# QKV prologue rework (bias and key gate folded into the projection matmuls, q/k normalised in place) and a two-step finish of the expert sum

A Trainium2 kernel in raw Bass, reviewed for correctness before it was run.

## The reference

~~~python
import numpy as np
import jax
import jax.numpy as jnp
def _softmax(x, axis=-1):
    return jax.nn.softmax(x, axis=axis)
def _gelu(x):
    return jax.nn.gelu(x, approximate=True)
def _silu(x):
    return jax.nn.silu(x)
def _sigmoid(x):
    return jax.nn.sigmoid(x)
def _layernorm(x, axis=-1, eps=1e-05):
    m = jnp.mean(x, axis=axis, keepdims=True)
    v = jnp.var(x, axis=axis, keepdims=True)
    return (x - m) / jnp.sqrt(v + eps)
def _scatter_add(tgt, idx, src, axis=0):
    return tgt.at[idx].add(src)
def _segment_sum(src, seg, n):
    return jax.ops.segment_sum(src, seg, n)
kernel_name = 'mk_sandwich_d1_jaxref_r8_2fe901'
def setup_inputs(seed: int=0):
    np.random.seed(seed)
    _w = jnp.asarray
    def _L0_attn_setup():
        import jax, jax.numpy as jnp
        import numpy as np
        DIM = 128
        HEADS = 16
        HEAD_DIM = DIM // HEADS
        THRESH = 0.29514
        SHARP = 15.0
        LN_EPS = 1e-05
        NORM_EPS = 1e-12
        def _l2norm(t):
            n = jnp.sqrt(jnp.sum(t * t, axis=-1, keepdims=True))
            return t / jnp.maximum(n, NORM_EPS)
        key = jax.random.key(seed)
        ks = jax.random.split(key, 8)
        s = 1.0 / np.sqrt(DIM)
        sg = 1.0 / np.sqrt(HEAD_DIM)
        return {'x': jax.random.normal(ks[0], (2, 256, DIM), dtype=jnp.float32), 'Wq': jax.random.uniform(ks[1], (DIM, DIM), jnp.float32, -s, s), 'Wk': jax.random.uniform(ks[2], (DIM, DIM), jnp.float32, -s, s), 'Wv': jax.random.uniform(ks[3], (DIM, DIM), jnp.float32, -s, s), 'gq': jax.random.uniform(ks[4], (HEAD_DIM,), jnp.float32, -sg, sg), 'gk': jax.random.uniform(ks[5], (HEAD_DIM,), jnp.float32, -sg, sg), 'Wo': jax.random.uniform(ks[6], (DIM, DIM), jnp.float32, -s, s), 'bo': jax.random.uniform(ks[7], (DIM,), jnp.float32, -s, s), 'ln_w': jnp.ones((DIM,), jnp.float32), 'ln_b': jnp.zeros((DIM,), jnp.float32)}
    _L0_attn_in = _L0_attn_setup()
    def _L0_ffn_setup():
        import jax, jax.numpy as jnp
        import numpy as np
        B, S, D, F, E, K = (4, 256, 128, 512, 8, 2)
        FS = 128
        LN_EPS = 1e-05
        def _swiglu(x, gu_w, dn_w):
            gate, up = jnp.split(x @ gu_w, 2, axis=-1)
            gate = jnp.clip(gate, -10.0, 10.0)
            return jax.nn.silu(gate) * up @ dn_w
        key = jax.random.key(seed)
        ks = jax.random.split(key, 6)
        s = 0.02
        return {'x': jax.random.normal(ks[0], (B, S, D), jnp.float32), 'ln_gamma': jnp.ones((D,), jnp.float32), 'ln_beta': jnp.zeros((D,), jnp.float32), 'router_w': jax.random.normal(ks[1], (D, E), jnp.float32) * s, 'gate_up_w': jax.random.normal(ks[2], (E, D, 2 * F), jnp.float32) * s, 'down_w': jax.random.normal(ks[3], (E, F, D), jnp.float32) * s, 'shared_gate_up_w': jax.random.normal(ks[4], (D, 2 * FS), jnp.float32) * s, 'shared_down_w': jax.random.normal(ks[5], (FS, D), jnp.float32) * s}
    _L0_ffn_in = _L0_ffn_setup()
    _d = {'L0_attn_x': _L0_attn_in['x'], 'L0_attn_Wq': _L0_attn_in['Wq'], 'L0_attn_Wk': _L0_attn_in['Wk'], 'L0_attn_Wv': _L0_attn_in['Wv'], 'L0_attn_gq': _L0_attn_in['gq'], 'L0_attn_gk': _L0_attn_in['gk'], 'L0_attn_Wo': _L0_attn_in['Wo'], 'L0_attn_bo': _L0_attn_in['bo'], 'L0_attn_ln_w': _L0_attn_in['ln_w'], 'L0_attn_ln_b': _L0_attn_in['ln_b'], 'L0_ffn_ln_gamma': _L0_ffn_in['ln_gamma'], 'L0_ffn_ln_beta': _L0_ffn_in['ln_beta'], 'L0_ffn_router_w': _L0_ffn_in['router_w'], 'L0_ffn_gate_up_w': _L0_ffn_in['gate_up_w'], 'L0_ffn_down_w': _L0_ffn_in['down_w'], 'L0_ffn_shared_gate_up_w': _L0_ffn_in['shared_gate_up_w'], 'L0_ffn_shared_down_w': _L0_ffn_in['shared_down_w']}
    _x0 = _d['L0_attn_x']
    _d['L0_attn_x'] = jax.random.normal(jax.random.fold_in(jax.random.key(seed), 1), (1, 2048, 128), dtype=_x0.dtype)
    del _x0
    return _d
def reference(L0_attn_x, L0_attn_Wq, L0_attn_Wk, L0_attn_Wv, L0_attn_gq, L0_attn_gk, L0_attn_Wo, L0_attn_bo, L0_attn_ln_w, L0_attn_ln_b, L0_ffn_ln_gamma, L0_ffn_ln_beta, L0_ffn_router_w, L0_ffn_gate_up_w, L0_ffn_down_w, L0_ffn_shared_gate_up_w, L0_ffn_shared_down_w):
    def _L0_attn_ref(x, Wq, Wk, Wv, gq, gk, Wo, bo, ln_w, ln_b):
        import jax, jax.numpy as jnp
        import numpy as np
        DIM = 128
        HEADS = 16
        HEAD_DIM = DIM // HEADS
        THRESH = 0.29514
        SHARP = 15.0
        LN_EPS = 1e-05
        NORM_EPS = 1e-12
        def _l2norm(t):
            n = jnp.sqrt(jnp.sum(t * t, axis=-1, keepdims=True))
            return t / jnp.maximum(n, NORM_EPS)
        B, T, D = x.shape
        mu = jnp.mean(x, axis=-1, keepdims=True)
        var = jnp.mean((x - mu) ** 2, axis=-1, keepdims=True)
        x_norm = (x - mu) / jnp.sqrt(var + LN_EPS) * ln_w + ln_b
        def split_heads(t):
            return t.reshape(B, T, HEADS, HEAD_DIM).transpose(0, 2, 1, 3)
        q = _l2norm(split_heads(x_norm @ Wq))
        k = _l2norm(split_heads(x_norm @ Wk))
        v = split_heads(x @ Wv)
        align = jnp.einsum('bhtd,bhsd->bhts', q, k)
        resonance = jax.nn.sigmoid((align - THRESH) * SHARP)
        gate_q = jnp.einsum('bhtd,d->bht', q, gq)
        gate_k = jnp.einsum('bhsd,d->bhs', k, gk)
        modulation = resonance * gate_q[..., :, None] * gate_k[..., None, :]
        collapse = jnp.einsum('bhts,bhsd->bhtd', modulation, v)
        collapse = collapse.transpose(0, 2, 1, 3).reshape(B, T, D)
        return collapse @ Wo + bo
    def _L0_ffn_ref(x, ln_gamma, ln_beta, router_w, gate_up_w, down_w, shared_gate_up_w, shared_down_w):
        import jax, jax.numpy as jnp
        import numpy as np
        B, S, D, F, E, K = (4, 256, 128, 512, 8, 2)
        FS = 128
        LN_EPS = 1e-05
        def _swiglu(x, gu_w, dn_w):
            gate, up = jnp.split(x @ gu_w, 2, axis=-1)
            gate = jnp.clip(gate, -10.0, 10.0)
            return jax.nn.silu(gate) * up @ dn_w
        b, s, d = x.shape
        xf = x.reshape(-1, d)
        mu = jnp.mean(xf, axis=-1, keepdims=True)
        var = jnp.var(xf, axis=-1, keepdims=True)
        xn = (xf - mu) * jax.lax.rsqrt(var + LN_EPS) * ln_gamma + ln_beta
        logits = xn @ router_w
        probs = jax.nn.softmax(logits, axis=-1)
        topv, topi = jax.lax.top_k(probs, K)
        topv = topv / jnp.sum(topv, axis=-1, keepdims=True)
        comb = jnp.sum(jax.nn.one_hot(topi, E, dtype=xn.dtype) * topv[..., None], axis=1)
        out = jnp.zeros_like(xf)
        for e in range(E):
            out = out + comb[:, e:e + 1] * _swiglu(xn, gate_up_w[e], down_w[e])
        out = out + _swiglu(xn, shared_gate_up_w, shared_down_w)
        return out.reshape(b, s, d)
    x = L0_attn_x
    x = x + _layernorm(_L0_attn_ref(_layernorm(x, axis=-1), L0_attn_Wq, L0_attn_Wk, L0_attn_Wv, L0_attn_gq, L0_attn_gk, L0_attn_Wo, L0_attn_bo, L0_attn_ln_w, L0_attn_ln_b), axis=-1)
    x = x + _layernorm(_L0_ffn_ref(_layernorm(x, axis=-1), L0_ffn_ln_gamma, L0_ffn_ln_beta, L0_ffn_router_w, L0_ffn_gate_up_w, L0_ffn_down_w, L0_ffn_shared_gate_up_w, L0_ffn_shared_down_w), axis=-1)
    return x
_drawn_inputs = setup_inputs
def setup_inputs(seed=0):
    import zlib
    import numpy as np
    out = dict(_drawn_inputs(seed))
    spreads = {'L0_attn_ln_w': (1.0, 0.2),
     'L0_attn_ln_b': (0.0, 0.1),
     'L0_ffn_ln_gamma': (1.0, 0.2),
     'L0_ffn_ln_beta': (0.0, 0.1)}
    factors = {}
    for name, (base, spread) in spreads.items():
        noise = np.random.default_rng([zlib.crc32(name.encode()), seed]).standard_normal(out[name].shape)
        drawn = base * np.exp(spread * noise) if base else spread * noise
        out[name] = jnp.asarray(drawn.astype(out[name].dtype))
    for name, factor in factors.items():
        out[name] = (out[name] * factor).astype(out[name].dtype)
    return out
~~~

## The kernel before

This version passed the check below.

Parts that the change does not touch are left out, as marked.

~~~python
from contextlib import ExitStack
import concourse.bass as bass
from concourse import mybir
P = 128
T = 2048
D = 128
H = 16
HD = D // H
SLOTS = 4
G = 4
NG = H // G
TB = 512
SUB = TB // P
NB = T // TB
ST = T // P
E = 8
F = 512
FC = F // P
NT = 15
NU = NT + 1
WE = 2 * F + FC * D
GS, DS = 3, 5
ROUNDS = NG * ST
LAG = 3
THRESH, SHARP, EPS, NORM_EPS = 0.29514, 15.0, 1e-5, 1e-12
QK_SCALE = 64.0
RSQRT_MAGIC = 1597463007.0
# ... lines 28 to 33 left out
ALU = mybir.AluOpType
ACT = mybir.ActivationFunctionType
AX_X = mybir.AxisListType.X
LOW_SLOT, HIGH_AGAIN, LOW_AGAIN = (1, 2), (2, 1), (3, 3)
C_ID, C_MA, C_MB, C_IO = 0, P, 2 * P, 3 * P
C_FULL, C_UPTO, C_TILE = C_IO + E, C_IO + E + SUB, C_IO + E + SUB + E * E
V_LNW, V_LNB, V_GAM, V_BET, V_GQ, V_GK, V_BO = 0, 1, 2, 3, 4, 5, 5 + HD
V_GROW, V_BROW = V_BO + D, V_BO + 2 * D
NCONST, NVEC = C_TILE + NT, 5 + HD + 3 * D
K_IDENT, K_UNDER, K_ONES = 0, P, 2 * P
S_X, S_W, S_D, S_HI, S_LO, S_SIG, S_PROD, S_OUT, S_GAM, S_BET, S_RX = range(11)
X_TOP, HID_BITS = 14, 22
OUT_ROUND, TURN_ROUND, ROUTE_ROUND, RANK_ROUND, SHARED_ROUND, FINISH_ROUND = 1, 7, 8, 10, 13, 17
FIRST_UNIT, LAST_UNIT = 20, 57
PROJECT_ROUND = LAST_UNIT + LAG + 1
MAX_ROUND, BOUND_ROUND, SCALE_ROUND, SPLIT_ROUND = 17, 26, 29, 33
PROLOGUE = [("tokens", 0), ("project", 0), ("tokens", 1), ("square", 0), ("project", 1), ("high", 0),
            ("square", 1), ("turn", 0), ("tokens", 2), ("rounds", 1), ("high", 1), ("project", 2),
            ("square", 2), ("turn", 1), ("tokens", 3), ("rounds", 1), ("high", 2), ("project", 3), ("rounds", 1),
            ("square", 3), ("turn", 2), ("rounds", 2), ("high", 3), ("rounds", 3), ("turn", 3)]
WIDE_FROM, WIDE_TO = 9, 60
def score_pair(n):
    return (n - 2 * WIDE_FROM) % 3 if 2 * WIDE_FROM <= n < 2 * WIDE_TO else n % 2
# ... lines 57 to 62 left out
def build(nc, x, wqkv, vecs, consts, ident16, wo, router, gu, down, out):
    ctx = ExitStack()
    with ctx:
        def sb(name, shape, dt=F32):
            return ctx.enter_context(nc.sbuf_tensor(name, shape, dt))
        def sem(name):
            return ctx.enter_context(nc.semaphore(name))
# ... lines 70 to 146 left out
        res = sb("res", [P, 2, G, TB])
        NQK = 2 * SUB * H
        with ExitStack() as pro_ctx:
            def scratch(name, shape, dt=F32):
                return pro_ctx.enter_context(nc.sbuf_tensor(name, shape, dt))
            x_sb = scratch("x_sb", [P, ST, D])
            w_qkv = scratch("w_qkv", [P, 3 * D])
            lnb_all = scratch("lnb_all", [P, P])
            b_qk = scratch("b_qk", [P, 2 * D])
            ssq = scratch("ssq", [P, NQK])
            rn = scratch("rn", [P, NQK])
            rn_t = scratch("rn_t", [P, NQK])
            gk_prod = scratch("gk_prod", [P, SUB * H, HD])
            gk_s = scratch("gk_s", [P, SUB * H])
            pwork = scratch("pwork", [P, 12 * TB])
        hT = pwork[:, 0:TB]
        raw = [m.rearrange("p (s n) -> p s n", s=SUB)
               for m in (pwork[:, TB:4 * TB], coll[:, 0:3, :].rearrange("p g t -> p (g t)"))]
        q_out = y_tok[:].rearrange("p n s d -> p (n s d)").bitcast(F16).rearrange("p (g t) -> p g t", g=NG)
        qk = pwork[:, 4 * TB:6 * TB].rearrange("p (w n) -> p w n", w=2)
        sq = pwork[:, 6 * TB:8 * TB].rearrange("p (n d) -> p n d", d=HD)
        split = pwork[:, 8 * TB:12 * TB].bitcast(F16).rearrange(
            "p (w n s d) -> p w n s d", w=2, s=SLOTS, d=HD)
        q_dram = nc.dram_tensor("q_dram", (NB, P, NG, TB), F16).ap()
        gu_dram = nc.dram_tensor("gu_dram", (E, P, 4 * F), F16).ap()
        dn_dram = nc.dram_tensor("dn_dram", (E, P, 2 * FC * D), F16).ap()
        bound_dram = nc.dram_tensor("bound_dram", (P * 3,), F32).ap()
        xs_dram = nc.dram_tensor("xs_dram", (NT * P, 2 * D), F16).ap()
        ys_dram = nc.dram_tensor("ys_dram", (NT * P, D), F32).ap()
        S = ctx.enter_context(nc.psum_tensor("S", [P, G, TB], F32))
        AV = ctx.enter_context(nc.psum_tensor("AV", [P, TB], F32))
        GB = ctx.enter_context(nc.psum_tensor("GB", [P, TB], F32))
        UO = ctx.enter_context(nc.psum_tensor("UO", [P, 2, TB], F32))
        UB, OB = UO[:, 0, :], UO[:, 1, :]
        ident = const_sb[:, C_ID:C_ID + P]
        iota = const_sb[:, C_IO:C_IO + E]
        def col(n):
            return vec_sb[:, n:n + 1]
        in_x = sem("in_x")
# ... lines 186 to 209 left out
        gu_loaded = [sem(f"gu_loaded{n}") for n in range(GS)]
        dn_loaded = [sem(f"dn_loaded{n}") for n in range(DS)]
        y_ready = sem("y_ready")
        y_saved = sem("y_saved")
        y_gathered = sem("y_gathered")
        setup = sem("setup")
        bias_mm = sem("bias_mm")
        pro = sem("pro")
        h_ready = sem("h_ready")
        hT_mm = sem("hT_mm")
        hT_ready = sem("hT_ready")
        qkv_mm = sem("qkv_mm")
        raw_ready = sem("raw_ready")
        qk_ready = sem("qk_ready")
        sq_ready = sem("sq_ready")
        unit_ready = sem("unit_ready")
        hi_ready = sem("hi_ready")
        lo_ready = sem("lo_ready")
        repeated = sem("repeated")
        vg_ready = sem("vg_ready")
        qk_tr = sem("qk_tr")
        qk_copied = sem("qk_copied")
# ... lines 232 to 292 left out
        class Steps:
            def __init__(self, eng, s, base):
                self.eng, self.s, self.base, self.n = eng, s, base, 0
            def count(self, ins):
                self.n += 1
                ins.then_inc(self.s, 1)
            def after(self, n):
                self.eng.wait_ge(self.s, self.base + n)
            def __call__(self, ins, alone=False):
                self.count(ins)
                self.eng.wait_ge(self.s, self.base + self.n)
                if alone:
                    self.eng.memset(pause[:], 0.0)
        def wait(eng, s, value):
            if not isinstance(value, int) or value > 0:
                eng.wait_ge(s, value)
        block = ctx.enter_context(nc.Block())
        @block.sync
        def _(sp):
            sp.dma_start(x_sb[:, 0:SUB, :], x[:, 0:SUB, :]).then_inc(in_x, 16)
            sp.dma_start(w_qkv[:], wqkv).then_inc(in_qkv, 16)
            for dst, src in ((wo_sb, wo), (rw_sb, router)):
                sp.dma_start(dst[:], src).then_inc(in_w, 16)
            sp.dma_start(x_sb[:, SUB:ST, :], x[:, SUB:ST, :]).then_inc(in_xs, 16)
            for e in range(E + 1):
                sp.dma_start(gu_in(e), gu[:, e * 2 * F:e * 2 * F + (2 * F if e < E else 2 * P)]).then_inc(in_weights[e // 3], 16)
# ... lines 319 to 328 left out
            def residual(i):
                wait(sp, out_ready, i - 2)
                sp.dma_start(x1[i % 2], x[:, (i - 1) * SUB:i * SUB, :]).then_inc(in_x1, 16)
            def save_weights(e):
# ... lines 333 to 346 left out
            def load_tiles(i, n):
                t0, t1 = ((0, 2), (2, 8), (8, NT))[n]
                if n == 0:
                    sp.wait_ge(scattered, i * 2 * SUB * 16)
                    wait(sp, tile_mm, (i - 1) * NT)
                sp.dma_start(xg[:, t0:t1, :], xs_dram[t0 * P:t1 * P, :].rearrange("(n p) d -> p n d", p=P)).then_inc(tiles_in[n], 16)
            def save_y(i, t):
                if t == 0:
                    wait(sp, y_gathered, (i - 1) * 2 * SUB * 16)
                sp.wait_ge(y_ready, (i - 1) * NU + t + 2)
                sp.dma_start(ys_dram[t * P:(t + 1) * P, :], y_out[:, t, :]).then_inc(y_saved, 16)
# ... lines 358 to 405 left out
        def _(pool):
            nc.gpsimd.memset(gu_ring[:].rearrange("p n d -> p (n d)")[:, 0:NT * 2 * D], 0.0).then_inc(cleared, 1)
            for b in range(NB):
                for done, src, dst in ((hi_ready, (0, 0), HIGH_AGAIN), (lo_ready, LOW_SLOT, LOW_AGAIN)):
                    for w in (0, 1):
                        pool.wait_ge(done, b * 2 + w + 1)
                        nc.gpsimd.tensor_scalar(split[:, w, :, dst[w], :], split[:, w, :, src[w], :], 1.0, 0.0,
                                                ALU.mult, ALU.add).then_inc(repeated, 1)
            def scatter(i):
                pool.wait_ge(slot_ready, i)
# ... lines 416 to 418 left out
                for n in range(3):
                    wait(pool, tiles_in[n], (i - 1) * 16)
                for n in (0, 1):
                    for j in range(SUB):
# ... lines 423 to 425 left out
            def gather(i):
                pool.wait_ge(y_saved, i * NT * 16)
                if i == 1:
                    pool.wait_ge(q_saved, NB * 16)
                wait(pool, out_ready, i - 1)
                for n in (0, 1):
                    for j in range(SUB):
                        nc.gpsimd.indirect_dma_start(
                            y_tok[:, n, j, :], None, ys_dram,
                            bass.IndirectOffsetOnAxis(ap=slot[:, i % 2, n * SUB + j:n * SUB + j + 1], axis=0)).then_inc(y_gathered, 16)
            for i in range(1, NB + 1):
                if i > 1:
# ... lines 438 to 448 left out
        def _(act):
            for dst, src in ((const_sb, consts), (vec_sb, vecs), (id16, ident16)):
                act.dma_start(dst[:], src).then_inc(in_const, 16)
            act.wait_ge(setup, 1)
            nc.scalar.activation(twt[:, 0, 0, 0:1], sig_bias[:], ACT.Sigmoid).then_inc(act_warm, 1)
            def transposed(b):
                act.wait_ge(hT_mm, b + 1)
                wait(act, qkv_mm, b * SUB)
                nc.scalar.activation(hT, UB, ACT.Copy).then_inc(hT_ready, 1)
            def project(b):
                if b >= 2:
                    act.wait_ge(vg_ready, b - 1)
                for j in range(SUB):
                    act.wait_ge(qkv_mm, b * SUB + j + 1)
                    nc.scalar.activation(raw[b % 2][:, j, :], (GB, OB)[j % 2][:, 0:3 * D], ACT.Copy).then_inc(raw_ready, 1)
            def square(b):
                act.wait_ge(qk_ready, b * SUB + SUB)
                nc.scalar.activation(sq, qk.rearrange("p w n -> p (w n)").rearrange("p (n d) -> p n d", d=HD),
                                     ACT.Square).then_inc(sq_ready, 1)
            def high_parts(b):
                act.wait_ge(unit_ready, b + 1)
                for w in (0, 1):
                    nc.scalar.activation(split[:, w, :, 0, :], qk[:, w, :].rearrange("p (n d) -> p n d", d=HD),
                                         ACT.Copy).then_inc(hi_ready, 1)
            def turn(b):
                for n in range(4):
                    if n == 0 and b >= 2:
                        act.wait_ge(q_saved, b * 16)
                    act.wait_ge(qk_tr, b * 4 + n + 1)
                    nc.scalar.activation(*turned_bank(b, n), ACT.Copy).then_inc(qk_copied, 1)
            def silu(i, c):
                n = (i - 1) * NU + c
                act.wait_ge(gate_clipped, n + 1)
                if c >= 2:
                    act.wait_ge(hid_ready, n - 1)
                nc.scalar.activation(sg[c % 2], gate_c[c % 2], ACT.Sigmoid, scale=scale(S_SIG)).then_inc(sg_ready, 1)
            def tile_copied(i, t):
                act.wait_ge(tile_mm, (i - 1) * NT + t + 1)
                if t >= 3:
                    act.wait_ge(up_mm, (i - 1) * NU + t - 1)
                nc.scalar.activation(xT[:, t % 3, :], tile_bank(i, t), ACT.Copy).then_inc(tile_turned, 1)
            def hidden_high(i, c):
                n = (i - 1) * NU + c
                act.wait_ge(hid_ready, n + 1)
                if c >= LAG:
                    act.wait_ge(down_mm, n - LAG + 1)
                nc.scalar.activation(hid_hi[:, c % LAG], hid[c % 2], ACT.Copy).then_inc(hid_high, 1)
            def top_weights(i):
                act.wait_ge(diff_ready, i)
                nc.scalar.activation(twt[:, i % 2, 0, :], tdiff[:], ACT.Sigmoid, scale=-1.0).then_inc(twt_ready, 1)
                nc.scalar.activation(twt[:, i % 2, 1, :], tdiff[:], ACT.Sigmoid).then_inc(twt_ready, 1)
            def sigmoids(i, k):
                for half in (0, 1):
                    act.wait_ge(score_mm, i * 2 * ROUNDS + 2 * k + half + 1)
                    nc.scalar.activation(
                        res[:, k % 2, 2 * half:2 * half + 2, :].rearrange("p h t -> p (h t)"),
# ... lines 505 to 529 left out
            for u in range(NU + 1):
                if u < NU:
                    silu(NB, u)
                for t in turned_with(u):
                    tile_copied(NB, t)
                if u > 0:
                    hidden_high(NB, u - 1)
        @block.tensor
        def _(pe):
            pe.wait_ge(setup, 3)
            pe.wait_ge(in_qkv, 16)
            pe.wait_ge(in_const, 3 * 16)
            nc.tensor.matmul(GB[:, 0:2 * D], lnb_all[:], w_qkv[:, 0:2 * D], start=True, stop=True).then_inc(bias_mm, 1)
            def turn_hidden(b, turned):
                pe.wait_ge(h_ready, b * SUB + SUB)
                wait(pe, qk_copied, 4 * turned)
                wait(pe, hT_ready, b)
                for j in range(SUB):
                    mm = nc.tensor.transpose(UB[:, j * P:(j + 1) * P], tok[:, j, :], ident)
                mm.then_inc(hT_mm, 1)
            def project_qkv(b, turned):
                pe.wait_ge(hT_ready, b + 1)
                if b == 0:
                    pe.wait_ge(setup, 5)
                wait(pe, qk_copied, 4 * turned)
                for j in range(SUB):
                    wait(pe, raw_ready, max(b * SUB + j - 1, 0))
                    nc.tensor.matmul((GB, OB)[j % 2][:, 0:3 * D], hT[:, j * P:(j + 1) * P], w_qkv[:],
                                     start=True, stop=True).then_inc(qkv_mm, 1)
            def turn_qk(b, projected, tokens):
                pe.wait_ge(raw_ready, projected * SUB)
                pe.wait_ge(hT_ready, tokens)
                pe.wait_ge(hi_ready, b * 2 + 2)
                for n in range(4):
                    pe.wait_ge(lo_ready, b * 2 + n // 2 + 1)
                    pe.wait_ge(repeated, b * 4 + n // 2 + 3)
                    if n >= 2:
                        pe.wait_ge(qk_copied, b * 4 + n - 1)
                    bank = (UB, OB)[n % 2][:].bitcast(F16)
                    for gg in (0, 1):
                        for j in range(SUB):
# ... lines 571 to 575 left out
            def scores(i, k):
# ... lines 577 to 581 left out
                for j in range(G):
                    if j % 2 == 0:
                        wait(pe, sig_done, scores_before(2 * (i * ROUNDS + k) + j // 2))
                        if (i, k, j) == (0, WIDE_FROM, 0):
                            pe.wait_ge(qk_copied, 4 * NB)
# ... lines 587 to 591 left out
            def values(i, k):
                g, s = k // ST, k % ST
                if s == 0:
                    wait(pe, coll_ready, i * NG + g)
                if i == 0:
                    pe.wait_ge(vg_ready, s // SUB + 1)
                for j in range(G):
                    if j % 2 == 0:
                        pe.wait_ge(sig_done, i * 2 * ROUNDS + 2 * k + j // 2 + 1)
                    mm = nc.tensor.matmul(AV[32 * j:32 * j + HD, :], vg[:, s, G * g + j, :], res[:, k % 2, j, :],
                                          start=s == 0, stop=s == ST - 1)
                mm.then_inc(av_mm, 1)
            def gate_rows(i, g, before):
                pe.wait_ge(*before)
                if i == 0 and g == 0:
                    pe.wait_ge(setup, 8)
                nc.tensor.matmul(GB[:], gm_a[:], qT[:, g, :], start=True, stop=False)
                nc.tensor.matmul(GB[:], gm_b[:], qT[:, g, :], start=False, stop=True).then_inc(gateb_mm, 1)
            def project_first(i, g, bank_reader):
                if g == 0:
                    pe.wait_ge(*bank_reader)
                    if i == 0:
# ... lines 614 to 644 left out
            def turn_tile(i, t):
# ... lines 646 to 653 left out
                mm.then_inc(tile_mm, 1)
            def three_passes(bank, w_hi, w_lo, v_hi, v_lo, first=True, last=True):
                for n, (w, v) in enumerate(((w_hi, v_hi), (w_hi, v_lo), (w_lo, v_hi))):
                    mm = nc.tensor.matmul(bank, w, v, start=first and n == 0, stop=last and n == 2)
                return mm
            def expand(bank, u, m, w):
                if u == 0:
                    g = gu_shared[:].rearrange("p (h w n) -> p h w n", h=2, w=2)
# ... lines 662 to 778 left out
        def _(dve):
            v = nc.vector
            v.memset(sig_bias[:], -SHARP * THRESH).then_inc(setup, 1)
            v.memset(AV[:], 0.0).then_inc(setup, 1)
            v.memset(pause[:], 0.0).then_inc(out_saved, 16)
            s_var, s_t, s_fac = (small[:, n, :] for n in range(3))
            def stats(link, src, first=0, count=SUB):
                for j in range(count):
                    ins = v.bn_stats(bst[:, j, :], src(j))
# ... lines 788 to 791 left out
                aggregate(link, first, count)
            def aggregate(link, first=0, count=SUB):
                for j in range(count):
                    ins = v.bn_aggr(mv[:, first + j, :], bst[:, j, :])
                    if j < count - 1:
                        link.count(ins)
                    else:
                        link(ins)
            def variance(link, out, j0, j1, second):
                e = (1.0 + EPS, EPS * EPS) if second else (1.0, EPS)
                link(v.tensor_scalar(out, mv[:, j0:j1, 1], *e, ALU.mult, ALU.add))
            link = Steps(dve, pro, 0)
            def norms(j0, j1):
                stats(link, lambda j: x_sb[:, j0 + j, :], j0, j1 - j0)
                for n in (0, 1):
                    variance(link, var12[:, n, j0:j1], j0, j1, n)
                rsqrt(link, var12[:, :, j0:j1], fac12[:, :, j0:j1], fac_t[:, :, j0:j1])
                if j0 == 0:
                    dve.wait_ge(in_const, 3 * 16)
                    v.tensor_copy(lnb_all[:], col(V_LNB).to_broadcast([P, P])).then_inc(setup, 1)
                link(v.tensor_tensor(fac2[:, j0:j1], fac12[:, 0, j0:j1], var12[:, 0, j0:j1], ALU.mult))
                link(v.tensor_tensor(fac2[:, j0:j1], fac2[:, j0:j1], fac12[:, 1, j0:j1], ALU.mult))
            def tokens(b):
                wait(dve, hT_mm, b)
                for j in range(b * SUB, (b + 1) * SUB):
                    v.tensor_scalar(tok[:, j % SUB, :], x_sb[:, j, :], mv[:, j, 0:1], fac12[:, 0, j:j + 1],
                                    ALU.subtract, ALU.mult).then_inc(h_ready, 1)
            def set_up():
                dve.wait_ge(bias_mm, 1)
                v.tensor_copy(b_qk[:], GB[:, 0:2 * D]).then_inc(setup, 1)
                v.tensor_scalar(w_qkv[:, 0:2 * D], w_qkv[:, 0:2 * D], col(V_LNW), None, ALU.mult).then_inc(setup, 1)
            def gate_weights():
                v.tensor_copy(gq16[:, 0:1], col(V_GQ)).then_inc(setup, 1)
                dve.wait_ge(setup, 6)
                link(v.tensor_tensor(gq_parts[:, 0:1], col(V_GQ), gq16[:, 0:1], ALU.subtract))
                link(v.tensor_copy(gq16[:, 1:2], gq_parts[:, 0:1]))
                link(v.tensor_tensor(gq_parts[:, 1:2], gq_parts[:, 0:1], gq16[:, 1:2], ALU.subtract))
                link(v.tensor_copy(gq16[:, 2:3], gq_parts[:, 1:2]))
                link(v.tensor_copy(gq_parts[:, 2:5], gq16[:, 0:3]))
                link(v.tensor_scalar(gm_t[:], const_sb[:, C_MA:C_MA + P], gq_parts[:, 2:3], None, ALU.mult))
                v.scalar_tensor_tensor(out=gm_a[:], in0=const_sb[:, C_MB:C_MB + P], scalar=gq_parts[:, 3:4], in1=gm_t[:],
                                       op0=ALU.mult, op1=ALU.add).then_inc(setup, 1)
                v.tensor_scalar(gm_b[:], const_sb[:, C_MA:C_MA + P], gq_parts[:, 4:5], None, ALU.mult).then_inc(setup, 1)
            unit_k = qk[:, 1, :].rearrange("p (n d) -> p n d", d=HD)
            unit_q = qk[:, 0, :].rearrange("p (n d) -> p n d", d=HD)
            def unit(b):
                wait(dve, hi_ready, b * 2)
                wait(dve, lo_ready, b * 2)
                for j in range(SUB):
                    dve.wait_ge(raw_ready, b * SUB + j + 1)
                    v.scalar_tensor_tensor(
                        out=qk[:, :, j * D:(j + 1) * D], in0=raw[b % 2][:, j, 0:2 * D].rearrange("p (w n) -> p w n", w=2),
                        scalar=fac2[:, b * SUB + j:b * SUB + j + 1], in1=b_qk[:].rearrange("p (w n) -> p w n", w=2),
                        op0=ALU.mult, op1=ALU.add).then_inc(qk_ready, 1)
                dve.wait_ge(qk_ready, b * SUB + SUB)
                gk = vec_sb[:, V_GK:V_GK + HD].unsqueeze(1).to_broadcast([P, SUB * H, HD])
                link(v.tensor_tensor(gk_prod[:], unit_k, gk, ALU.mult))
                link(v.tensor_reduce(gk_s[:], gk_prod[:], AX_X, ALU.add))
                if 0 < b < NB - 1:
                    tokens(b + 1)
                dve.wait_ge(sq_ready, b + 1)
                link(v.tensor_reduce(ssq[:], sq, AX_X, ALU.add))
                link(v.tensor_scalar(ssq[:], ssq[:], NORM_EPS * NORM_EPS, None, ALU.max))
                rsqrt(link, ssq[:], rn[:], rn_t[:])
                link.count(v.tensor_tensor(gk_s[:], gk_s[:], rn[:, NQK // 2:NQK], ALU.mult))
                link(v.tensor_scalar(rn_t[:], rn[:], QK_SCALE, None, ALU.mult))
                both = qk.rearrange("p w n -> p (w n)").rearrange("p (n d) -> p n d", d=HD)
                v.tensor_tensor(both, both, rn_t[:].unsqueeze(2).to_broadcast([P, NQK, HD]), ALU.mult).then_inc(unit_ready, 1)
            def gated_values(b):
                v.tensor_tensor(vg[:, b * SUB:(b + 1) * SUB, :, :],
                                raw[b % 2][:, :, 2 * D:3 * D].rearrange("p s (h d) -> p s h d", d=HD),
                                gk_s[:].rearrange("p (s h) -> p s h", s=SUB).unsqueeze(3).to_broadcast([P, SUB, H, HD]),
                                ALU.mult).then_inc(vg_ready, 1)
            def low_parts(b):
                for w, of in ((0, unit_q), (1, unit_k)):
                    dve.wait_ge(hi_ready, b * 2 + w + 1)
                    v.tensor_tensor(split[:, w, :, LOW_SLOT[w], :], of, split[:, w, :, 0, :], ALU.subtract).then_inc(lo_ready, 1)
            dve.wait_ge(in_x, 16)
            norms(0, SUB)
            tokens(0)
            set_up()
            dve.wait_ge(in_xs, 16)
            norms(SUB, ST)
            tokens(1)
            for b in range(NB):
                unit(b)
# ... lines 878 to 884 left out
            def collapse(i, g):
                dve.wait_ge(av_mm, i * ROUNDS + (g + 1) * ST)
                dve.wait_ge(gateb_copied, i * NG + g + 1)
                if g == 0:
                    wait(dve, proj_mm, i)
                v.tensor_tensor(coll[:, g, :], AV[:], gate_q[:], ALU.mult).then_inc(coll_ready, 1)
            def attention_out(i, link):
                dve.wait_ge(proj_mm, i)
# ... lines 893 to 922 left out
            def expert_in(i):
                dve.wait_ge(n2_mm, i)
                v.tensor_scalar(xnT, UB, scale(S_GAM), scale(S_BET), ALU.mult, ALU.add).then_inc(xn_ready, 1)
            def shared_in(i):
                dve.wait_ge(xn_ready, i * 3 - 2)
                v.tensor_copy(xn_hi[:], xnT).then_inc(xn_ready, 1)
                dve.wait_ge(xn_ready, i * 3 - 1)
                v.tensor_tensor(xn_lo[:], xnT, xn_hi[:], ALU.subtract).then_inc(xn_ready, 1)
            def rows_scaled(i, link):
                rows = [grow[:, n, :].unsqueeze(1).to_broadcast([P, SUB, D]) for n in (0, 1)]
                link(v.tensor_tensor(xa, tok[:], rows[0], ALU.mult))
                link(v.tensor_tensor(xa, xa, rows[1], ALU.add))
            def rows_split(i):
                wait(dve, scattered, (i - 1) * 2 * SUB * 16)
                v.tensor_copy(xrow[:, :, 0:D], xa).then_inc(row_ready, 1)
                dve.wait_ge(row_ready, i * 2 - 1)
                v.tensor_tensor(xrow[:, :, D:2 * D], xa, xrow[:, :, 0:D], ALU.subtract).then_inc(row_ready, 1)
            def choose(i, link):
                dve.wait_ge(router_mm, i)
                link(v.tensor_copy(logit[:], OB[:, 0:SUB * E].rearrange("p (s e) -> p s e", s=SUB)), alone=True)
                for j in range(SUB):
# ... lines 944 to 946 left out
                    else:
                        link(ins)
                v.tensor_tensor(tdiff[:], top[:, :, 1], top[:, :, 0], ALU.subtract).then_inc(diff_ready, 1)
                for j in range(SUB):
                    ins = v.max_index(topi[:, j, :], top[:, j, :], logit[:, j, :])
# ... lines 952 to 956 left out
                for n in (0, 1):
                    link(v.tensor_tensor(hot[:, n], iota.unsqueeze(1).to_broadcast([P, SUB, E]),
                                         topf[:, :, n:n + 1].to_broadcast([P, SUB, E]), ALU.is_equal))
                v.tensor_tensor(mask[:], hot[:, 0], hot[:, 1], ALU.add).then_inc(mask_ready, 1)
            def places(i, link):
                dve.wait_ge(rank_mm, i)
# ... lines 963 to 993 left out
            def hidden_low(i, u):
# ... lines 995 to 1000 left out
                dve.wait_ge(hid_high, n + 1)
                v.tensor_tensor(hid_lo[:, u % LAG], hid[u % 2], hid_hi[:, u % LAG], ALU.subtract).then_inc(hid_split, 1)
            def tile_copied(i, t):
                dve.wait_ge(tile_mm, (i - 1) * NT + max(t + 1, 2))
# ... lines 1005 to 1007 left out
            def outputs(i, u):
# ... lines 1009 to 1012 left out
                if u == 1:
                    wait(dve, y_saved, (i - 1) * NT * 16)
                v.tensor_scalar(y_out[:, u - 1, :], y_bank(i, u), scale(S_OUT), None, ALU.mult).then_inc(y_ready, 1)
            def drain(i, n):
# ... lines 1017 to 1065 left out
            def split_weights(e):
# ... lines 1067 to 1075 left out
                for s, to, src in ((S_W, gu_to, gu_in(e)), (S_D, dn_to, down_in(e))):
                    w = to.shape[1] // 2
                    link.count(v.tensor_scalar(to[:, 0:w], src, scale(s), None, ALU.mult))
                    hi.append(link.n)
                for n, (s, to, src) in enumerate(((S_W, gu_to, gu_in(e)), (S_D, dn_to, down_in(e)))):
                    w = to.shape[1] // 2
                    link.after(hi[n])
                    ins = v.scalar_tensor_tensor(out=to[:, w:2 * w], in0=src, scalar=scale(s), in1=to[:, 0:w],
                                                 op0=ALU.mult, op1=ALU.subtract)
                    if n == 0:
                        link.count(ins)
                    else:
                        ins.then_inc(weights_split, 1)
            def finish(i, link):
                dve.wait_ge(y_gathered, i * 2 * SUB * 16)
                for n in (0, 1):
                    for j in range(SUB):
                        link.count(v.scalar_tensor_tensor(out=acc[:, j, :], in0=y_tok[:, n, j, :], scalar=twt[:, i % 2, n, j:j + 1],
                                                          in1=acc[:, j, :], op0=ALU.mult, op1=ALU.add))
                    link.after(link.n)
                stats(link, lambda j: acc[:, j, :])
                variance(link, s_var, 0, SUB, False)
                rsqrt(link, s_var, s_fac, s_t)
                for j in range(SUB):
                    link.count(v.tensor_scalar(acc[:, j, :], acc[:, j, :], mv[:, j, 0:1], s_fac[:, j:j + 1],
                                               ALU.subtract, ALU.mult))
                link.after(link.n)
                dve.wait_ge(out_saved, i * 16)
                v.tensor_tensor(result, acc, x1[i % 2], ALU.add).then_inc(out_ready, 1)
            def gates(i, g):
                dve.wait_ge(gateb_mm, i * NG + g + 1)
                wait(dve, coll_ready, i * NG + g)
                v.tensor_scalar(gate_q[:], GB[:], 1.0 / QK_SCALE, None, ALU.mult).then_inc(gateb_copied, 1)
            def rounds(i, experts):
                for k in range(ROUNDS):
                    if experts:
                        if k == OUT_ROUND:
                            attention_out(i, link)
                        if k == TURN_ROUND:
                            expert_in(i)
                        if k == ROUTE_ROUND:
                            choose(i, link)
                            rows_scaled(i, link)
                        if k == RANK_ROUND:
                            places(i, link)
                            rows_split(i)
                            shared_in(i)
                        if k == FINISH_ROUND and i > 1:
                            finish(i - 1, link)
                        for u in range(NU):
                            for part in (0, 1, 2):
                                if unit_round(u, part) == k:
                                    unit_part(i, u, part)
                        if LAST_UNIT < k <= LAST_UNIT + LAG:
# ... lines 1130 to 1146 left out
            for i in range(1, NB):
                rounds(i, True)
            collapse(NB - 1, NG - 1)
            attention_out(NB, link)
            expert_in(NB)
            choose(NB, link)
            rows_scaled(NB, link)
            places(NB, link)
            rows_split(NB)
            shared_in(NB)
            finish(NB - 1, link)
            for u in range(NU):
                for part in (0, 2, 1) if u == 0 else (0, 1, 2):
                    unit_part(NB, u, part)
            for n in range(LAG):
                drain(NB, n)
            finish(NB, link)
def _layout(inputs):
    import numpy as np
    a = {k[3:]: np.asarray(v) for k, v in inputs.items()}
    f = np.float32
    rows = np.arange(P)
    same_head = rows[:, None] // 32 == rows[None, :] // 32
    first = (rows[:, None] % 32) < 16
    consts = np.concatenate([np.eye(P), same_head & first, same_head & ~first,
                             np.broadcast_to(np.arange(E), (P, E)), np.broadcast_to(P * np.arange(SUB), (P, SUB)),
                             np.broadcast_to(np.tri(E).reshape(1, -1), (P, E * E)),
                             np.broadcast_to(np.arange(NT), (P, NT))], axis=1).astype(f)
    half = np.concatenate([np.eye(P), np.triu(np.ones((P, P)), 1), np.ones((P, P))], axis=1).astype(np.float16)
    gq = np.tile(a["attn_gq"], P // HD)[:, None]
    gk = np.broadcast_to(a["attn_gk"], (P, HD))
    bo = np.broadcast_to(a["attn_bo"], (P, D))
    vecs = np.concatenate([a["attn_ln_w"][:, None], a["attn_ln_b"][:, None], a["ffn_ln_gamma"][:, None],
                           a["ffn_ln_beta"][:, None], gq, gk, bo] + [
                               np.broadcast_to(a[n], (P, D)) for n in ("ffn_ln_gamma", "ffn_ln_beta")], axis=1)
    wo = np.zeros((G, 32, NG, D), f)
    wo[:, :HD] = a["attn_Wo"].reshape(NG, G, HD, D).transpose(1, 2, 0, 3)
    gu = np.concatenate([a["ffn_gate_up_w"].transpose(1, 0, 2).reshape(D, E * 2 * F), a["ffn_shared_gate_up_w"]], axis=1)
    down = np.concatenate([a["ffn_down_w"].reshape(E * FC, P, D), a["ffn_shared_down_w"][None]]).transpose(1, 0, 2)
    down = down.reshape(P, (E * FC + 1) * D)
    return {
        "x": a["attn_x"].reshape(ST, P, D).transpose(1, 0, 2),
        "wqkv": np.concatenate([a["attn_Wq"], a["attn_Wk"], a["attn_Wv"]], axis=1),
        "vecs": vecs, "consts": consts, "ident16": half,
        "wo": wo.reshape(P, NG, D), "router": a["ffn_router_w"], "gu": gu, "down": down,
    }
def kernel(**inputs):
    import numpy as _np
    import concourse.bacc as _bacc
    from concourse import mybir as _mybir
    from concourse.bass_utils import run_bass_kernel_spmd as _run
    nc = _bacc.Bacc("TRN2", target_bir_lowering=False, num_devices=1)
    arrays, args = {}, []
    for name, a in _layout(inputs).items():
        a = _np.ascontiguousarray(a)
        arrays[f"in_{name}"] = a
        args.append(nc.dram_tensor(f"in_{name}", a.shape, _mybir.dt.from_np(a.dtype), kind="ExternalInput").ap())
    args.append(nc.dram_tensor("out_0", (P, ST, D), _mybir.dt.float32, kind="ExternalOutput").ap())
# ... lines 1205 to 1209 left out
~~~

## The change

The layer-norm bias, the weight scaling and the per-head key gate move into the projection. Each token tile takes an accumulating pair of matmuls for q, k and 16 gate columns, plus one matmul for v, so the separate `qk` buffer and its DVE pass disappear. Tokens now carry the combined factor of both layer norms, and `fac2` converts v back through the key gate. The end of each expert block is split into `sum_up` and `finish`, run three rounds apart, so the DVE work is spread more evenly.

~~~diff
--- before.py
+++ after.py
@@ -15,8 +15,9 @@
 ST = T // P
 E = 8
 F = 512
 FC = F // P
+NQKV = 3 * D + H
 NT = 15
 NU = NT + 1
 WE = 2 * F + FC * D
 GS, DS = 3, 5
@@ -42,13 +43,14 @@
 NCONST, NVEC = C_TILE + NT, 5 + HD + 3 * D
 K_IDENT, K_UNDER, K_ONES = 0, P, 2 * P
 S_X, S_W, S_D, S_HI, S_LO, S_SIG, S_PROD, S_OUT, S_GAM, S_BET, S_RX = range(11)
 X_TOP, HID_BITS = 14, 22
-OUT_ROUND, TURN_ROUND, ROUTE_ROUND, RANK_ROUND, SHARED_ROUND, FINISH_ROUND = 1, 7, 8, 10, 13, 17
+OUT_ROUND, TURN_ROUND, ROUTE_ROUND, RANK_ROUND, SHARED_ROUND = 1, 7, 8, 10, 13
+SUM_ROUND, FINISH_ROUND = 14, 17
 FIRST_UNIT, LAST_UNIT = 20, 57
 PROJECT_ROUND = LAST_UNIT + LAG + 1
 MAX_ROUND, BOUND_ROUND, SCALE_ROUND, SPLIT_ROUND = 17, 26, 29, 33
-PROLOGUE = [("tokens", 0), ("project", 0), ("tokens", 1), ("square", 0), ("project", 1), ("high", 0),
+PROLOGUE = [("tokens", 0), ("project", 0), ("square", 0), ("tokens", 1), ("project", 1), ("high", 0),
             ("square", 1), ("turn", 0), ("tokens", 2), ("rounds", 1), ("high", 1), ("project", 2),
             ("square", 2), ("turn", 1), ("tokens", 3), ("rounds", 1), ("high", 2), ("project", 3), ("rounds", 1),
             ("square", 3), ("turn", 2), ("rounds", 2), ("high", 3), ("rounds", 3), ("turn", 3)]
 WIDE_FROM, WIDE_TO = 9, 60
@@ -149,22 +151,22 @@
         with ExitStack() as pro_ctx:
             def scratch(name, shape, dt=F32):
                 return pro_ctx.enter_context(nc.sbuf_tensor(name, shape, dt))
             x_sb = scratch("x_sb", [P, ST, D])
-            w_qkv = scratch("w_qkv", [P, 3 * D])
+            w_qkv = scratch("w_qkv", [P, NQKV])
+            w_scaled = scratch("w_scaled", [P, 2 * D + H])
             lnb_all = scratch("lnb_all", [P, P])
-            b_qk = scratch("b_qk", [P, 2 * D])
             ssq = scratch("ssq", [P, NQK])
             rn = scratch("rn", [P, NQK])
             rn_t = scratch("rn_t", [P, NQK])
-            gk_prod = scratch("gk_prod", [P, SUB * H, HD])
+            gk_prod = scratch("gk_prod", [P, H, HD])
             gk_s = scratch("gk_s", [P, SUB * H])
             pwork = scratch("pwork", [P, 12 * TB])
         hT = pwork[:, 0:TB]
         raw = [m.rearrange("p (s n) -> p s n", s=SUB)
-               for m in (pwork[:, TB:4 * TB], coll[:, 0:3, :].rearrange("p g t -> p (g t)"))]
+               for m in (pwork[:, TB:TB + SUB * NQKV], coll[:].rearrange("p g t -> p (g t)")[:, 0:SUB * NQKV])]
+        heads = [m[:, :, 0:2 * D].rearrange("p s (n d) -> p s n d", d=HD) for m in raw]
         q_out = y_tok[:].rearrange("p n s d -> p (n s d)").bitcast(F16).rearrange("p (g t) -> p g t", g=NG)
-        qk = pwork[:, 4 * TB:6 * TB].rearrange("p (w n) -> p w n", w=2)
         sq = pwork[:, 6 * TB:8 * TB].rearrange("p (n d) -> p n d", d=HD)
         split = pwork[:, 8 * TB:12 * TB].bitcast(F16).rearrange(
             "p (w n s d) -> p w n s d", w=2, s=SLOTS, d=HD)
         q_dram = nc.dram_tensor("q_dram", (NB, P, NG, TB), F16).ap()
@@ -212,16 +214,14 @@
         y_ready = sem("y_ready")
         y_saved = sem("y_saved")
         y_gathered = sem("y_gathered")
         setup = sem("setup")
-        bias_mm = sem("bias_mm")
         pro = sem("pro")
         h_ready = sem("h_ready")
         hT_mm = sem("hT_mm")
         hT_ready = sem("hT_ready")
         qkv_mm = sem("qkv_mm")
         raw_ready = sem("raw_ready")
-        qk_ready = sem("qk_ready")
         sq_ready = sem("sq_ready")
         unit_ready = sem("unit_ready")
         hi_ready = sem("hi_ready")
         lo_ready = sem("lo_ready")
@@ -456,21 +456,20 @@
                 wait(act, qkv_mm, b * SUB)
                 nc.scalar.activation(hT, UB, ACT.Copy).then_inc(hT_ready, 1)
             def project(b):
                 if b >= 2:
-                    act.wait_ge(vg_ready, b - 1)
+                    act.wait_ge(lo_ready, 2 * b - 2)
                 for j in range(SUB):
                     act.wait_ge(qkv_mm, b * SUB + j + 1)
-                    nc.scalar.activation(raw[b % 2][:, j, :], (GB, OB)[j % 2][:, 0:3 * D], ACT.Copy).then_inc(raw_ready, 1)
+                    nc.scalar.activation(raw[b % 2][:, j, :], (GB, OB)[j % 2][:, 0:NQKV], ACT.Copy).then_inc(raw_ready, 1)
             def square(b):
-                act.wait_ge(qk_ready, b * SUB + SUB)
-                nc.scalar.activation(sq, qk.rearrange("p w n -> p (w n)").rearrange("p (n d) -> p n d", d=HD),
-                                     ACT.Square).then_inc(sq_ready, 1)
+                act.wait_ge(raw_ready, b * SUB + SUB)
+                nc.scalar.activation(sq.rearrange("p (s n) d -> p s n d", s=SUB), heads[b % 2], ACT.Square).then_inc(sq_ready, 1)
             def high_parts(b):
                 act.wait_ge(unit_ready, b + 1)
                 for w in (0, 1):
-                    nc.scalar.activation(split[:, w, :, 0, :], qk[:, w, :].rearrange("p (n d) -> p n d", d=HD),
-                                         ACT.Copy).then_inc(hi_ready, 1)
+                    nc.scalar.activation(split[:, w, :, 0, :].rearrange("p (s h) d -> p s h d", s=SUB),
+                                         heads[b % 2][:, :, w * H:(w + 1) * H, :], ACT.Copy).then_inc(hi_ready, 1)
             def turn(b):
                 for n in range(4):
                     if n == 0 and b >= 2:
                         act.wait_ge(q_saved, b * 16)
@@ -535,12 +534,10 @@
                 if u > 0:
                     hidden_high(NB, u - 1)
         @block.tensor
         def _(pe):
-            pe.wait_ge(setup, 3)
             pe.wait_ge(in_qkv, 16)
             pe.wait_ge(in_const, 3 * 16)
-            nc.tensor.matmul(GB[:, 0:2 * D], lnb_all[:], w_qkv[:, 0:2 * D], start=True, stop=True).then_inc(bias_mm, 1)
             def turn_hidden(b, turned):
                 pe.wait_ge(h_ready, b * SUB + SUB)
                 wait(pe, qk_copied, 4 * turned)
                 wait(pe, hT_ready, b)
@@ -549,14 +546,16 @@
                 mm.then_inc(hT_mm, 1)
             def project_qkv(b, turned):
                 pe.wait_ge(hT_ready, b + 1)
                 if b == 0:
-                    pe.wait_ge(setup, 5)
+                    pe.wait_ge(setup, 4)
                 wait(pe, qk_copied, 4 * turned)
                 for j in range(SUB):
                     wait(pe, raw_ready, max(b * SUB + j - 1, 0))
-                    nc.tensor.matmul((GB, OB)[j % 2][:, 0:3 * D], hT[:, j * P:(j + 1) * P], w_qkv[:],
-                                     start=True, stop=True).then_inc(qkv_mm, 1)
+                    bank, h, n = (GB, OB)[j % 2], hT[:, j * P:(j + 1) * P], 2 * D + H
+                    nc.tensor.matmul(bank[:, 0:n], lnb_all[:], w_qkv[:, 0:n], start=True, stop=False)
+                    nc.tensor.matmul(bank[:, 0:n], h, w_scaled[:], start=False, stop=True)
+                    nc.tensor.matmul(bank[:, n:NQKV], h, w_qkv[:, n:NQKV], start=True, stop=True).then_inc(qkv_mm, 1)
             def turn_qk(b, projected, tokens):
                 pe.wait_ge(raw_ready, projected * SUB)
                 pe.wait_ge(hT_ready, tokens)
                 pe.wait_ge(hi_ready, b * 2 + 2)
@@ -603,9 +602,9 @@
                 mm.then_inc(av_mm, 1)
             def gate_rows(i, g, before):
                 pe.wait_ge(*before)
                 if i == 0 and g == 0:
-                    pe.wait_ge(setup, 8)
+                    pe.wait_ge(setup, 7)
                 nc.tensor.matmul(GB[:], gm_a[:], qT[:, g, :], start=True, stop=False)
                 nc.tensor.matmul(GB[:], gm_b[:], qT[:, g, :], start=False, stop=True).then_inc(gateb_mm, 1)
             def project_first(i, g, bank_reader):
                 if g == 0:
@@ -808,22 +807,24 @@
                 rsqrt(link, var12[:, :, j0:j1], fac12[:, :, j0:j1], fac_t[:, :, j0:j1])
                 if j0 == 0:
                     dve.wait_ge(in_const, 3 * 16)
                     v.tensor_copy(lnb_all[:], col(V_LNB).to_broadcast([P, P])).then_inc(setup, 1)
-                link(v.tensor_tensor(fac2[:, j0:j1], fac12[:, 0, j0:j1], var12[:, 0, j0:j1], ALU.mult))
-                link(v.tensor_tensor(fac2[:, j0:j1], fac2[:, j0:j1], fac12[:, 1, j0:j1], ALU.mult))
+                link(v.tensor_tensor(fac2[:, j0:j1], fac12[:, 1, j0:j1], var12[:, 1, j0:j1], ALU.mult))
+                link(v.tensor_tensor(fac2[:, j0:j1], fac2[:, j0:j1], fac12[:, 0, j0:j1], ALU.mult))
             def tokens(b):
                 wait(dve, hT_mm, b)
                 for j in range(b * SUB, (b + 1) * SUB):
-                    v.tensor_scalar(tok[:, j % SUB, :], x_sb[:, j, :], mv[:, j, 0:1], fac12[:, 0, j:j + 1],
+                    v.tensor_scalar(tok[:, j % SUB, :], x_sb[:, j, :], mv[:, j, 0:1], fac12[:, 1, j:j + 1],
                                     ALU.subtract, ALU.mult).then_inc(h_ready, 1)
             def set_up():
-                dve.wait_ge(bias_mm, 1)
-                v.tensor_copy(b_qk[:], GB[:, 0:2 * D]).then_inc(setup, 1)
-                v.tensor_scalar(w_qkv[:, 0:2 * D], w_qkv[:, 0:2 * D], col(V_LNW), None, ALU.mult).then_inc(setup, 1)
+                dve.wait_ge(in_qkv, 16)
+                gk = vec_sb[:, V_GK:V_GK + HD].unsqueeze(1).to_broadcast([P, H, HD])
+                link(v.tensor_tensor(gk_prod[:], w_qkv[:, D:2 * D].rearrange("p (h d) -> p h d", d=HD), gk, ALU.mult))
+                link(v.tensor_reduce(w_qkv[:, 2 * D:2 * D + H], gk_prod[:], AX_X, ALU.add))
+                v.tensor_scalar(w_scaled[:], w_qkv[:, 0:2 * D + H], col(V_LNW), None, ALU.mult).then_inc(setup, 1)
             def gate_weights():
                 v.tensor_copy(gq16[:, 0:1], col(V_GQ)).then_inc(setup, 1)
-                dve.wait_ge(setup, 6)
+                dve.wait_ge(setup, 5)
                 link(v.tensor_tensor(gq_parts[:, 0:1], col(V_GQ), gq16[:, 0:1], ALU.subtract))
                 link(v.tensor_copy(gq16[:, 1:2], gq_parts[:, 0:1]))
                 link(v.tensor_tensor(gq_parts[:, 1:2], gq_parts[:, 0:1], gq16[:, 1:2], ALU.subtract))
                 link(v.tensor_copy(gq16[:, 2:3], gq_parts[:, 1:2]))
@@ -831,42 +832,32 @@
                 link(v.tensor_scalar(gm_t[:], const_sb[:, C_MA:C_MA + P], gq_parts[:, 2:3], None, ALU.mult))
                 v.scalar_tensor_tensor(out=gm_a[:], in0=const_sb[:, C_MB:C_MB + P], scalar=gq_parts[:, 3:4], in1=gm_t[:],
                                        op0=ALU.mult, op1=ALU.add).then_inc(setup, 1)
                 v.tensor_scalar(gm_b[:], const_sb[:, C_MA:C_MA + P], gq_parts[:, 4:5], None, ALU.mult).then_inc(setup, 1)
-            unit_k = qk[:, 1, :].rearrange("p (n d) -> p n d", d=HD)
-            unit_q = qk[:, 0, :].rearrange("p (n d) -> p n d", d=HD)
             def unit(b):
-                wait(dve, hi_ready, b * 2)
-                wait(dve, lo_ready, b * 2)
-                for j in range(SUB):
-                    dve.wait_ge(raw_ready, b * SUB + j + 1)
-                    v.scalar_tensor_tensor(
-                        out=qk[:, :, j * D:(j + 1) * D], in0=raw[b % 2][:, j, 0:2 * D].rearrange("p (w n) -> p w n", w=2),
-                        scalar=fac2[:, b * SUB + j:b * SUB + j + 1], in1=b_qk[:].rearrange("p (w n) -> p w n", w=2),
-                        op0=ALU.mult, op1=ALU.add).then_inc(qk_ready, 1)
-                dve.wait_ge(qk_ready, b * SUB + SUB)
-                gk = vec_sb[:, V_GK:V_GK + HD].unsqueeze(1).to_broadcast([P, SUB * H, HD])
-                link(v.tensor_tensor(gk_prod[:], unit_k, gk, ALU.mult))
-                link(v.tensor_reduce(gk_s[:], gk_prod[:], AX_X, ALU.add))
                 if 0 < b < NB - 1:
                     tokens(b + 1)
                 dve.wait_ge(sq_ready, b + 1)
                 link(v.tensor_reduce(ssq[:], sq, AX_X, ALU.add))
                 link(v.tensor_scalar(ssq[:], ssq[:], NORM_EPS * NORM_EPS, None, ALU.max))
                 rsqrt(link, ssq[:], rn[:], rn_t[:])
-                link.count(v.tensor_tensor(gk_s[:], gk_s[:], rn[:, NQK // 2:NQK], ALU.mult))
+                rn_heads = rn[:].rearrange("p (s n) -> p s n", s=SUB)
+                gk_heads = gk_s[:].rearrange("p (s h) -> p s h", s=SUB)
                 link(v.tensor_scalar(rn_t[:], rn[:], QK_SCALE, None, ALU.mult))
-                both = qk.rearrange("p w n -> p (w n)").rearrange("p (n d) -> p n d", d=HD)
-                v.tensor_tensor(both, both, rn_t[:].unsqueeze(2).to_broadcast([P, NQK, HD]), ALU.mult).then_inc(unit_ready, 1)
+                v.tensor_tensor(heads[b % 2], heads[b % 2], rn_t[:].rearrange("p (s n) -> p s n", s=SUB).unsqueeze(3)
+                                .to_broadcast([P, SUB, 2 * H, HD]), ALU.mult).then_inc(unit_ready, 1)
+                link(v.tensor_tensor(gk_heads, raw[b % 2][:, :, 2 * D:2 * D + H], rn_heads[:, :, H:2 * H], ALU.mult))
+                link(v.tensor_tensor(gk_heads, gk_heads, fac2[:, b * SUB:(b + 1) * SUB].unsqueeze(2).to_broadcast([P, SUB, H]), ALU.mult))
             def gated_values(b):
                 v.tensor_tensor(vg[:, b * SUB:(b + 1) * SUB, :, :],
-                                raw[b % 2][:, :, 2 * D:3 * D].rearrange("p s (h d) -> p s h d", d=HD),
+                                raw[b % 2][:, :, 2 * D + H:NQKV].rearrange("p s (h d) -> p s h d", d=HD),
                                 gk_s[:].rearrange("p (s h) -> p s h", s=SUB).unsqueeze(3).to_broadcast([P, SUB, H, HD]),
                                 ALU.mult).then_inc(vg_ready, 1)
             def low_parts(b):
-                for w, of in ((0, unit_q), (1, unit_k)):
+                for w in (0, 1):
                     dve.wait_ge(hi_ready, b * 2 + w + 1)
-                    v.tensor_tensor(split[:, w, :, LOW_SLOT[w], :], of, split[:, w, :, 0, :], ALU.subtract).then_inc(lo_ready, 1)
+                    hi, lo = (split[:, w, :, n, :].rearrange("p (s h) d -> p s h d", s=SUB) for n in (0, LOW_SLOT[w]))
+                    v.tensor_tensor(lo, heads[b % 2][:, :, w * H:(w + 1) * H, :], hi, ALU.subtract).then_inc(lo_ready, 1)
             dve.wait_ge(in_x, 16)
             norms(0, SUB)
             tokens(0)
             set_up()
@@ -1085,16 +1076,17 @@
                     if n == 0:
                         link.count(ins)
                     else:
                         ins.then_inc(weights_split, 1)
-            def finish(i, link):
+            def sum_up(i, link):
                 dve.wait_ge(y_gathered, i * 2 * SUB * 16)
                 for n in (0, 1):
                     for j in range(SUB):
                         link.count(v.scalar_tensor_tensor(out=acc[:, j, :], in0=y_tok[:, n, j, :], scalar=twt[:, i % 2, n, j:j + 1],
                                                           in1=acc[:, j, :], op0=ALU.mult, op1=ALU.add))
                     link.after(link.n)
                 stats(link, lambda j: acc[:, j, :])
+            def finish(i, link):
                 variance(link, s_var, 0, SUB, False)
                 rsqrt(link, s_var, s_fac, s_t)
                 for j in range(SUB):
                     link.count(v.tensor_scalar(acc[:, j, :], acc[:, j, :], mv[:, j, 0:1], s_fac[:, j:j + 1],
@@ -1119,8 +1111,10 @@
                         if k == RANK_ROUND:
                             places(i, link)
                             rows_split(i)
                             shared_in(i)
+                        if k == SUM_ROUND and i > 1:
+                            sum_up(i - 1, link)
                         if k == FINISH_ROUND and i > 1:
                             finish(i - 1, link)
                         for u in range(NU):
                             for part in (0, 1, 2):
@@ -1153,14 +1147,16 @@
             rows_scaled(NB, link)
             places(NB, link)
             rows_split(NB)
             shared_in(NB)
+            sum_up(NB - 1, link)
             finish(NB - 1, link)
             for u in range(NU):
                 for part in (0, 2, 1) if u == 0 else (0, 1, 2):
                     unit_part(NB, u, part)
             for n in range(LAG):
                 drain(NB, n)
+            sum_up(NB, link)
             finish(NB, link)
 def _layout(inputs):
     import numpy as np
     a = {k[3:]: np.asarray(v) for k, v in inputs.items()}
@@ -1185,9 +1181,9 @@
     down = np.concatenate([a["ffn_down_w"].reshape(E * FC, P, D), a["ffn_shared_down_w"][None]]).transpose(1, 0, 2)
     down = down.reshape(P, (E * FC + 1) * D)
     return {
         "x": a["attn_x"].reshape(ST, P, D).transpose(1, 0, 2),
-        "wqkv": np.concatenate([a["attn_Wq"], a["attn_Wk"], a["attn_Wv"]], axis=1),
+        "wqkv": np.concatenate([a["attn_Wq"], a["attn_Wk"], np.zeros((D, H), f), a["attn_Wv"]], axis=1),
         "vecs": vecs, "consts": consts, "ident16": half,
         "wo": wo.reshape(P, NG, D), "router": a["ffn_router_w"], "gu": gu, "down": down,
     }
 def kernel(**inputs):
~~~

## The check

The check is the build for the chip, then a run in the instruction-level simulator with its race detector on. The run must end, and the outputs must be finite and agree with the reference within bounds. The ways it can end:

A. it passes
B. a data race: two accesses to the same memory (SBUF, PSUM or DRAM) that nothing orders, a PSUM bank conflict among them
C. a semaphore race: a wait that different increments can meet, or an increment or clear that is not ordered with a wait and can change what the wait sees
D. deadlock or hang: instructions wait on each other for ever, whether the build finds the cycle, the simulator stops, or the run times out
E. NaN or inf turns up in an output or on the way
F. wrong values: finite, but they differ from the reference by more than the check allows
G. a read of memory that was never written or still holds another tile's data, or an access out of bounds
H. the build refuses the kernel: no space, an operand or instruction that the hardware rules do not allow, or a check of the builder such as low-precision accumulation
I. the chip stops the program with an error

## The review, before the run

**Algebra.**
- `var12[1] = var(1+EPS)+EPS²`, so `fac12[1]` is the product of both norms and is the right factor for q and k.
- v needs `fac12[0]`. The new `fac2 = fac12[1]*var12[1]*fac12[0]` equals `fac12[0]/fac12[1]` and is multiplied into `gk_s`, which scales v.
- The gate columns hold Wk·gk. The bias matmul reads them unscaled and `w_scaled` carries `ln_w`, so bias and weight both come out right.

**Layout.**
- `NQKV` = 400 fits one 512-column bank. v starts at 272 in both `_layout` and `gated_values`.
- `raw[0]` spans pwork 512..2112, below `sq` at 3072.
- `raw[1]` takes 1600 of coll's 2048 columns. `collapse(0,0)` first writes coll after 16 value rounds, and the prologue has 8.
- `sq`, `ssq` and `rn` are now ordered (s, w, h). `rn_heads[:, :, H:2*H]` picks the keys, and `split` is still indexed s·H+h.
- Every new pattern has at most three free dimensions.

**PSUM.** The pair on `bank[:, 0:n]` closes before the third matmul's `start=True`. That start clears written-bits over the bank but keeps the data (Trainium skill, PSUM page). Nothing accumulates onto 0:272 afterwards. `qkv_mm` rides on the third matmul, and bank reuse still waits `raw_ready` at b*SUB+j-1.

**`setup` counts.**
- The increments are sig_bias 1, AV 2, lnb_all 3, w_scaled 4, gq16 5, gm_a 6, gm_b 7.
- The changed waits are 4, 5 and 7, which match.
- PE drops its wait for 3, but `project_qkv(0)` waits 4 before reading `lnb_all` or either weight tensor.
- DVE waits `in_qkv` itself before touching `w_qkv`. The reduce into columns 256..271 is linked before `w_scaled` reads them.

**`sq` reuse.** `square(b)` no longer waits on DVE. In `PROLOGUE`, `high(b-1)` precedes `square(b)` for b = 1, 2, 3. It waits `unit_ready`, which DVE raises after its linked reduction of `sq`. Closed.

**`raw` in place.**
- DVE multiplies after `sq_ready`. ACT raised that after waiting `raw_ready` for all four tiles, so v and gate columns are covered too.
- `high_parts` waits `unit_ready` and `low_parts` waits `hi_ready`.
- The old self-waits in `unit` protected the single `qk` buffer, which is gone.

**`raw` refilled, the place of least trust.**
- `project(b)` waits `lo_ready >= 2*b-2`, meaning `low_parts(b-2)` has finished. That gives 2 for b=2 and 4 for b=3.
- `gated_values(b-2)` also reads this buffer, and its place after `unit(b)` is not shown. The wait covers it only if it is issued before `low_parts`.
- That order fits the code. The gate products follow `unit_ready`, filling the time while ACT makes the high parts. The old `vg_ready` wait would have needed no change had `gated_values` come last.
- DVE is a strict FIFO, so the later increment then covers the earlier read.

**Deadlock.**
- ACT runs high0 before project2 and high1 before project3, so `lo_ready` can reach 2 and 4.
- `tokens(2)` inside `unit(1)` needs `hT_mm` 2, and `tokens(3)` needs 3. PE reaches 3 after turn 0, which of DVE's work needs nothing later than block 0's low parts. DVE has finished those.
- square2 and square3 precede turn1 and turn2 on ACT, and each needs nothing that DVE issues after the `sq_ready` wait it serves, so those waits are met.

**`sum_up`/`finish`.**
- `finish` stays at round 17, so `acc` is released to the next shared-expert output no earlier than before.
- `sum_up` at 14 writes `mv`. None of the steps shown for rounds 14 to 17 uses `mv`; the attention norm is at round 1.
- `y_tok` is refilled only after `out_ready`. `twt` alternates by i%2.
- `gather(i-1)` depends on `y_saved` and the earlier `out_ready`. Even queued behind `scatter(i)`, it needs only round-10 DVE work.
- Both tail calls come in pairs, in order.

**Scratch size.** The prologue scratch shrinks by 1408 bytes, so space is no concern. Anything sharing that region should first be used long after the prologue.

Numerics stay fp32, with the same fp16 split as before.

Chances: A 86, B 6, C 1, D 2, E 1, F 2, G 1, H 1, I 0.

Forecast: A.

## The result

The version passed the check. It also gave the right result on a Trainium2 chip.

## Why

The pass itself is shown. Which line carries which hazard is read from the code. The slips below were not run.

**Raw buffers refilled.** `project(2)` overwrites `raw[0]` and `project(3)` overwrites `raw[1]`. ACT first does `act.wait_ge(lo_ready, 2 * b - 2)`, which is 2 and 4, both low parts of block 0 and of block 1. `low_parts` waits `hi_ready`, and `high_parts` waits `unit_ready`, so the in-place multiply and the high parts are behind that count. `gated_values` also reads the buffer, and its place is in left-out lines. The race detector accepted the run, so some order exists. It is printed nowhere. By itself the old wait on `vg_ready` would not cover `low_parts` if that is issued after `gated_values`, since `low_parts` now reads `raw` instead of `qk`.

**In-place scaling.** DVE writes `heads[b % 2]` only after `dve.wait_ge(sq_ready, b + 1)`. ACT raised that after `act.wait_ge(raw_ready, b * SUB + SUB)`, so all four tiles are present and the squares are taken.

**`sq`.** `square(b)` no longer waits for anything DVE does in block b after its tokens. What protects `sq` is the list, whose walk by ACT is in left-out lines: `("high", 0)` stands before `("square", 1)`, and likewise for blocks 2 and 3. `high_parts(b-1)` waits `unit_ready` at b, raised after the linked reduction into `ssq`. Moving `("square", 1)` ahead of `("high", 0)`, as `("square", 0)` was moved ahead of `("tokens", 1)`, would have let ACT overwrite `sq` with no wait on that reduction.

**PSUM.** The q/k/gate pair closes before the v matmul starts in the same bank. By the Trainium skill's PSUM page, a starting matmul clears the written-bits of the whole bank in its quadrants and leaves the data. Placed between the two halves, the v matmul would have made the second half overwrite the bias.

**Layout.** The norms are now ordered tile, q or k, head. `rn_heads[:, :, H:2 * H]` follows that. The old slice `rn[:, NQK // 2:NQK]` would have taken q and k norms of the last two tiles. `raw[0]` ends at 512 + 1600 = 2112, below `sq` at 3072; `raw[1]` uses 1600 of 2048 columns of `coll`.

**Counts.** `setup` now runs 1 to 7, and the three changed waits are 4, 5 and 7. Had the wait stayed at 5, `project_qkv(0)` would have depended on `gate_weights`, whose place is not printed. A wait left at 8 in `gate_rows` would never have been met.

**Split finish.** `sum_up(i - 1)` at round 14 waits `y_gathered`. Its gather needs `out_ready` at i-2, raised by `finish(i - 2)` in the previous trip, so through `out_ready` DVE does not wait on its own future. If Pool queues `scatter(i)` first, that needs `slot_ready`; by the review's reading it is raised in round 10, before 14. Those lines are left out.

**Numbers.** The bias and weight folding are exercised, since the drawn `ln_w` and `ln_b` are spread away from 1 and 0. The `fac2` factor hardly is. Its value is the square root of (var12[1]/var12[0]), and with inputs of near unit variance this is 1 to within a few parts in a million. The bounds are not shown, but a wrong `fac2` near 1 would probably pass too. Its correctness rests on the algebra: 1/sqrt(var(1+EPS)+EPS²) is the product of both norms.

## On a chip

The simulator and its race detector judge the order of accesses in one run, while chip timing can differ; here the version also gave the right result on a Trainium2 chip, which the result states. That the second start in a bank keeps the finished data is measured on trn2 in the Trainium skill's PSUM page. How many chip runs there were is not shown.

## The review in hindsight

The forecast was right. The deciding step was the one on the refilled raw buffers: it computed the wait as 2 and 4, after the step before it had named the chain through `hi_ready` and `unit_ready`, and it said openly that the wait covers `gated_values` only if that is issued before `low_parts`. The pass agrees with an ordered buffer but does not show that particular order. The check of `sq` was also well found, because the protection lies in the order of `PROLOGUE` and not in a wait of `square` itself.

One real flaw: the deadlock paragraph states "DVE has finished those" of block 0's low parts, although where `low_parts` is issued lies in left-out lines; the review marked that gap for `gated_values` but not here. It also did not say that inputs of near unit variance leave `fac2` almost untested, so its algebra was the main support for the exact form of that factor.

## What to carry to other kernels

When a staging buffer is dropped and its readers move to the buffer before it, list every reader and in-place writer of that buffer again, on every engine, and check that the refill is ordered after each of them. When a wait is removed, find what still orders the reuse; it may be the wait of another step that a schedule list happens to put first. In one PSUM bank and quadrant, close an accumulating group before another matmul starts there. Ask also whether the drawn inputs can reveal a wrong factor: where the right factor is near 1 on all of them, a slip that also stays near 1 may not show in the run, so check it by algebra.
